# A change to a kernel

A Trainium2 kernel in raw Bass. Each change is traced through the code before it is run; then its result is given, and at the end why.

## The inputs

From the reference program:

~~~python
kernel_name = 'mk_seq_postln_d1_jaxref_r8_0fd8a5'
~~~

The reference program's inputs, by name, type and shape:

~~~text
L0_attn_x: float32 [32, 256, 128]
L0_attn_Ws: float32 [16, 128]
L0_attn_bs: float32 [16]
L0_attn_Wi: float32 [16, 128]
L0_attn_bi: float32 [16]
L0_attn_Wo: float32 [128, 16]
L0_attn_bo: float32 [128]
L0_attn_Wg: float32 [128, 128]
L0_attn_bg: float32 [128]
L0_attn_ln_w: float32 [128]
L0_attn_ln_b: float32 [128]
L0_attn_A: float32 [16, 16]
L0_ffn_gate_w: float32 [8, 128]
L0_ffn_gate_b: float32 [8]
L0_ffn_w1: float32 [8, 128, 176]
L0_ffn_b1: float32 [8, 176]
L0_ffn_w3: float32 [8, 128, 176]
L0_ffn_b3: float32 [8, 176]
L0_ffn_w2: float32 [8, 176, 128]
L0_ffn_b2: float32 [8, 128]
L0_ffn_sw1: float32 [128, 176]
L0_ffn_sb1: float32 [176]
L0_ffn_sw3: float32 [128, 176]
L0_ffn_sb3: float32 [176]
L0_ffn_sw2: float32 [176, 128]
L0_ffn_sb2: float32 [128]
~~~

## The kernel

This version passes the check below. Parts that the changes do not touch are left out, as marked.

~~~python
import concourse.bass as bass
from concourse import mybir
from contextlib import ExitStack
def rnn_gate_moe_block(nc, x, Ws, bs, Wi, bi, Wo, bo, Wg, bg, ln_w, ln_b, A,
                       gate_w, gate_b, w1, b1, w3, b3, w2, b2, sw1, sb1, sw3, sb3, sw2, sb2, out):
    fp32, bf16, int32 = mybir.dt.float32, mybir.dt.bfloat16, mybir.dt.int32
    ALU, ACT, AX = mybir.AluOpType, mybir.ActivationFunctionType, mybir.AxisListType
    B, S, D = x.shape
    N = A.shape[0]
    E, _, H = w1.shape
    P = 128
    STEPS = 16
    TOK = B * STEPS
    Q = TOK // P
    TILES = S // STEPS
    REST = H - P
    EPS = 1e-5
    FILLER, TAKEN = -2e30, -1e30
    ROUNDER = float(2 ** 23)
    EARLY = 10
    PAGE, HALF = 2 * P, 2
    PAGES = [-((E * (PAGE - 1) - 2 * TOK * EARLY) // PAGE)]
    PAGES.append((2 * TOK * TILES + E * (PAGE - 1)) // PAGE - PAGES[0])
    PHASES = (EARLY - 1, TILES - 1)
    STRIDE = TOK * TILES + PAGE
    ROW = D + 2
    DEST, GAIN = D, D + 1
    SLOTS_OUT = 2 * TOK * TILES
    W1A, W3A, WB, W2A, W2B, WIDE = 0, P, 2 * P, 3 * P, 4 * P, 5 * P
    BIAS = WB + REST
    REST3 = 64
    ONE, LARGE = 64, 64.0
    AT = dict(load=-56, in_stats=-44, in_rstd=-42, in_scale=-34, in_norm=-23, xnT=-18, xnT_out=-16, gate=-14, gate_out=-12, u=-4,
              ho=16, og=19, ogT=21, x1=23, mid_stats=25, mid_root0=26, mid_root1=27, mid_root2=28, mid_root3=29,
              mid_norm0=31, mid_norm1=33, second=34, x1T=36, x1T_out=38, logits=42, logits_out=43, shared=39)
    AT_OWN = {
        0: dict(AT, xnT=-19, xnT_out=-17, u=-10, gate=0, gate_out=2),
        1: dict(AT, in_norm=-17, xnT=-12, xnT_out=-11, u=-9, gate=-7, gate_out=-6),
        15: dict(AT, og=19, ogT=20, x1=21, mid_stats=22, mid_root0=23, mid_root1=23, mid_root2=24, mid_root3=24, mid_norm0=25,
                 mid_norm1=26, second=27, x1T=28, x1T_out=29, logits=31, logits_out=31)}
    GROUPS = [(0, 1), (2, 3), (4, 5), (6, 7), (8, 9), (10, 11), (12, 13), (14, 15)]
    ROUTE = dict(top=46, tanh=49, exp=51, score=54, best=56, take=60, choose=64, rank=73, place=75, weigh=77, count=77, table=78, scatter=77)
    ROUTE_LATE = {
        13: dict(top=46, tanh=47, exp=48, score=49, best=50, take=51, choose=52, rank=57, place=58, weigh=59, count=59, table=60, scatter=61),
        15: dict(top=33, tanh=33, exp=34, score=35, best=36, take=37, choose=38, rank=39, place=40, weigh=41, count=41, table=42, scatter=43)}
    PAD_AT, PAGES_FROM = 288, 250
    LOOK = 4
    NX, NW, NH, NY, NT, NE, NL, NG, NS, NP, NB = 10, 7, 3, 5, 5, 8, 5, 3, 3, 3, 4
    APART, FILL, AFTER, BETWEEN = 0, 0, 4, 3
    STAGES = ("T", "xT", "w3a", "w1a", "wb", "t3a", "za", "t3b", "zb", "silu", "down", "down_too", "out", "send")
    SPARSE = dict(zip(STAGES, (0, 0, 1, 2, 4, 2, 4, 8, 9, 12, 15, 16, 20, 21)))
    HOLE = dict(zip(STAGES, (0, 0, 1, 1, 2, 2, 3, 3, 4, 5, 7, 7, 9, 10)))
    DENSE = dict(zip(STAGES, (0, 0, 1, 1, 1, 1, 1, 1, 1, 1, 3, 3, 3, 4)))
    def at(what, k):
        return STEPS * k + AT_OWN.get(k, AT)[what]
    def routed(what, b):
        k = GROUPS[b][-1]
        return STEPS * k + ROUTE_LATE.get(k, ROUTE)[what]
    def event(what, n, after=0):
        found = [k for k in range(TILES) if at(what, k) == n - after]
        return found[0] if found else None
    def group(what, n):
        found = [b for b in range(len(GROUPS)) if routed(what, b) == n]
        return found[0] if found else None
    def group_of(k):
        return next(b for b, tiles in enumerate(GROUPS) if k in tiles)
    def closes(b):
        return GROUPS[b][-1] in PHASES
    def phase_of(b):
        return PHASES.index(GROUPS[b][-1])
    def lay_out_units():
        start = {at("shared", k): ("shared", k, 0) for k in range(TILES) if at("shared", k) < PAGES_FROM - 8}
        kept = [("shared", k, 1) for k in range(TILES)]
        kept += [("shared", k, 0) for k in range(TILES) if ("shared", k, 0) not in start.values()]
        for i, unit in enumerate(kept[:FILL]):
            start[PAGES_FROM - FILL + i] = unit
        among, behind = kept[FILL:len(kept) - AFTER], kept[len(kept) - AFTER:]
        n = PAGES_FROM
        for j in range(sum(PAGES)):
            start[n] = ("page", j, 0)
            n += 1
            if j % BETWEEN == BETWEEN - 1 and among:
                start[n] = among.pop(0)
                n += 1
        for unit in among + behind:
            start[n] = unit
            n += 1
        return [(n, *start[n]) for n in sorted(start)]
    UNITS = lay_out_units()
    UNIT_AT = {unit[0]: u for u, unit in enumerate(UNITS)}
    SHARED_UNIT = {unit[2:4]: u for u, unit in enumerate(UNITS) if unit[1] == "shared"}
    UNIT_OF_PAGE = {unit[2]: u for u, unit in enumerate(UNITS) if unit[1] == "page"}
    BASE_PAGE = [0, PAGES[0]]
    LATE = min(k for k in range(TILES) if at("x1T", k) >= STEPS * TILES)
    LATE_GROUP = min(b for b in range(len(GROUPS)) if routed("rank", b) > at("x1", LATE))
    HELD = [(at("x1T", k), at("x1T_out", k) + 1) for k in range(LATE)]
    HELD += [(routed("rank", b), routed("place", b)) for b in range(LATE_GROUP)]
    HELD += [(routed("count", b), routed("table", b)) for b in range(LATE_GROUP) if closes(b)]
    def lay_out_stages():
        slots, pages = [], []
        for n, kind, *rest in UNITS:
            pace = SPARSE if n < STEPS * (TILES - 1) else HOLE if n < PAGES_FROM else DENSE
            slot = {what: n + pace[what] for what in STAGES}
            if kind == "page":
                step = pace["xT"] - pace["T"]
                if slots:
                    slot["T"] = max(slot["T"], slots[-1]["xT"])
                if rest[0] >= NP:
                    slot["T"] = max(slot["T"], pages[-NP]["wb"] + 1 - step)
                while any(a < slot["T"] + step and slot["T"] < b or a == slot["T"] for a, b in HELD):
                    slot["T"] += 1
                slot["xT"] = max(slot["xT"], slot["T"] + step)
            if slots:
                old = slots[-1]
                if kind == "shared":
                    slot["T"] = slot["xT"] = old["xT"]
                slot["w3a"] = max(slot["w3a"], old["t3a"], slot["xT"] + (kind == "page"))
                slot["w3a"] = max(slot["w3a"], at("x1T_out", rest[0]) + 1) if kind == "shared" else slot["w3a"]
                slot["w1a"] = max(slot["w1a"], old["za"], slot["w3a"])
                slot["wb"] = max(slot["wb"], old["zb"])
                slot["wb"] = max(slot["wb"], slot["w1a"])
                slot["t3a"] = max(slot["t3a"], slot["w3a"])
                if len(slots) > 3:
                    slot["t3a"] = max(slot["t3a"], slots[-4]["silu"])
                slot["za"] = max(slot["za"], slot["t3a"], slot["w1a"], slots[-2]["silu"] if len(slots) > 1 else 0)
                slot["t3b"] = max(slot["t3b"], slot["wb"], slot["t3a"])
                slot["zb"] = max(slot["zb"], slot["t3b"], slot["za"])
                slot["silu"] = max(slot["silu"], slot["zb"], slots[-NH]["down_too"] if len(slots) >= NH else 0)
                slot["down"] = max(slot["down"], slot["silu"] + 1, old["out"] + 1)
                slot["down_too"] = max(slot["down_too"], slot["down"])
                slot["out"] = max(slot["out"], slot["down_too"])
                slot["send"] = max(slot["send"], slot["out"] + 1)
                for what in STAGES:
                    slot[what] = max(slot[what], old[what])
            slots.append(slot)
            if kind == "page":
                pages.append(slot)
        return slots
    SLOT = lay_out_stages()
    def stage(what, n):
        return [u for u, slot in enumerate(SLOT) if slot[what] == n]
    def units_at(n, *whats):
        return [u for u, slot in enumerate(SLOT) if any(slot[what] == n for what in whats)]
    def pages_at(what, n):
        return [(u, UNITS[u][2]) for u in stage(what, n) if UNITS[u][1] == "page"]
    def page_start(j):
        return UNITS[UNIT_OF_PAGE[j]][0]
    LOAD_AT = []
    for j in range(sum(PAGES)):
        n = page_start(j) - LOOK
        if j >= NW:
            n = max(n, SLOT[UNIT_OF_PAGE[j - NW]]["down_too"])
        if j >= NX:
            n = max(n, SLOT[UNIT_OF_PAGE[j - NX]]["send"])
        LOAD_AT.append(max(n, LOAD_AT[-1]) if LOAD_AT else n)
    SUM_AT = {k: SLOT[UNIT_OF_PAGE[sum(PAGES) - 1]]["send"] + 4 + 3 * k for k in range(TILES)}
    SUM_SLOT = {n: k for k, n in SUM_AT.items()}
    def summed(n, after):
        return SUM_SLOT.get(n - after)
    BEGIN, END = -48, max(SUM_AT.values()) + 14
    def scatters(n):
        found = []
        for b, tiles in enumerate(GROUPS):
            first = routed("scatter", b)
            rate = 2 if tiles[-1] in ROUTE_LATE else 1
            if n >= first:
                found += [(b, i) for i in range(2 * Q * len(tiles)) if n == first + i // rate]
        return found
    xv = x.rearrange("b (k tq q) d -> k b tq (q d)", tq=STEPS // Q, q=Q)
    ov = out.rearrange("b (k tq q) d -> k b tq (q d)", tq=STEPS // Q, q=Q)
    with ExitStack() as ctx:
        def sb(name, shape, dt=fp32):
            return ctx.enter_context(nc.sbuf_tensor(name, shape, dt))
        def pb(name, shape=(P, TOK)):
            return ctx.enter_context(nc.psum_tensor(name, list(shape), fp32))
        def sem(name):
            return ctx.enter_context(nc.semaphore(name))
        xs = nc.dram_tensor("xs", (E * STRIDE + PAGE, ROW), fp32).ap()
        ys = nc.dram_tensor("ys", (SLOTS_OUT + PAGE, D), fp32).ap()
        packed = nc.dram_tensor("packed", (E, P, WIDE), fp32).ap()
        ident = sb("ident", [P, P])
        neghalf = sb("neghalf", [P, Q])
        primer = sb("primer", [P, Q])
        root_a, root_b = sb("root_a", [P, Q]), sb("root_b", [P, Q])
        tri_f, tri = sb("tri_f", [P, P]), sb("tri", [P, P], bf16)
        ones = sb("ones", [P, P], bf16)
        region_i, region = sb("region_i", [P, E], int32), sb("region", [P, E], bf16)
        lower = sb("lower", [1, E, E])
        at_i, at_f = sb("at_i", [1, max(PAGES)], int32), sb("at_f", [1, max(PAGES)])
        start_i, start_f = sb("start_i", [1, E], int32), sb("start_f", [1, E])
        pad = sb("pad", [P, HALF, ROW])
        wp = [sb(f"wp{i}", [P, WIDE]) for i in range(NW)]
        passed, jump = ([wp[i][0:1, 0:PAGES[0] * E].rearrange("p (j e) -> p j e", e=E), sb(f"late{i}", [1, PAGES[1], E])] for i in range(2))
        xpT = [sb(f"xpT{i}", [D, PAGE]) for i in range(NP)]
        ws_t, wi_t, wsi_t = xpT[0][0:N, 0:D], xpT[0][0:N, D:2 * D], xpT[2][0:N, 0:D]
        wo_t = sb("wo_t", [D, N])
        vrow, vcol = xpT[2][0:32, D:2 * D], sb("vcol", [P, 32])
        brow = sb("brow", [4 * (E + 1), P])
        wg_t, gw_t, a_t = xpT[1][:, 0:D], xpT[1][0:E, D:2 * D], sb("a_t", [N, N])
        wsiT, woT, wgT, aT = sb("wsiT", [D, P]), sb("woT", [P, D]), sb("wgT", [D, D]), sb("aT", [P, P])
        gwT = sb("gwT", [D, E])
        bu, bgh = sb("bu", [N, 1]), sb("bgh", [D, 1])
        gb = sb("gb", [P, E])
        bgc, lnw, lnb = (vcol[:, i:i + 1] for i in range(3))
        bsc, bic = vcol[0:N, 3:4], vcol[0:N, 4:5]
        weights = sb("weights", [P, E + 1, WIDE])
        xt = [sb(f"xt{i}", [P, Q, D]) for i in range(NT)]
        xn = sb("xn", [P, Q, D])
        xnT = [sb(f"xnT{i}", [D, TOK]) for i in range(2)]
        gth = [sb(f"gth{i}", [D, TOK]) for i in range(NG)]
        hT = [sb(f"hT{i}", [P, TOK]) for i in range(2)]
        og = sb("og", [D, TOK])
        x1r = [sb(f"x1r{i}", [P, Q, D]) for i in range(2)]
        x1 = sb("x1", [P, NE * 2 * Q, ROW])
        x1T = [[sb(f"x1T{h}_{i}", [D, PAGE]) for i in range(n)] for h, n in enumerate((NS, TILES))]
        yb = [sb(f"yb{k}", [P, Q, D]) for k in range(TILES)]
        NORMS = {"in": 2, "mid": 2, "out": 3}
        stats = {w: [sb(f"stats_{w}{i}", [P, Q, 6]) for i in range(NORMS[w])] for w in NORMS}
        mv = {w: [sb(f"mv_{w}{i}", [P, Q, 2]) for i in range(NORMS[w])] for w in NORMS}
        ve = {w: [sb(f"ve_{w}{i}", [P, Q]) for i in range(NORMS[w])] for w in NORMS}
        rstd = {w: [sb(f"rstd_{w}{i}", [P, Q]) for i in range(NORMS[w])] for w in NORMS}
        shift = {w: [sb(f"shift_{w}{i}", [P, Q]) for i in range(NORMS[w])] for w in NORMS}
        J = 2 * Q
        lg = [sb(f"lg{i}", [P, J, E]) for i in range(2)]
        row = {w: sb(f"row_{w}", [P, J]) for w in ("max", "sum", "inv")}
        ex8 = {w: sb(f"ex8_{w}", [P, J, E]) for w in ("ls", "th", "den", "rec", "r1", "r2", "ex", "sc", "wt")}
        bz, taken = sb("bz", [P, J, 2 * E]), sb("taken", [P, J, 2 * E])
        top, best = sb("top", [P, J, 8]), sb("best", [P, J, 8])
        sel = sb("sel", [P, J, E], bf16)
        new = sb("new", [P, E])
        held = [sb(f"held{i}", [P, E], bf16) for i in range(2)]
        srow, both = sb("srow", [P, J, E]), sb("both", [P, J])
        place = sb("place", [P, 2, J])
        place_i = [sb(f"place_i{i}", [P, 2, J], int32) for i in range(NB)]
        hot, won = sb("hot", [P, 2, J, E]), sb("won", [P, 2, J, E])
        count, over, whole = sb("count", [1, E]), sb("over", [1, E]), sb("whole", [1, E])
        rounded, skip = sb("rounded", [1, E]), sb("skip", [1, E])
        prod, upto = sb("prod", [1, E, E]), sb("upto", [1, E])
        expert_f, first_f = sb("expert_f", [1, max(PAGES)]), sb("first_f", [1, max(PAGES)])
        end_f = sb("end_f", [1, E])
        page_expert = [sb(f"page_expert{c}", [1, PAGES[c]], int32) for c in range(2)]
        page_first = [sb(f"page_first{c}", [1, PAGES[c]], int32) for c in range(2)]
        page_end = sb("page_end", [1, E], int32)
        short, room, done, behind = sb("short", [1, E]), sb("room", [1, E]), sb("done", [1, E + 1]), sb("behind", [1, E])
        left = sb("left", [1, E])
        xp = [sb(f"xp{i}", [P, HALF, ROW]) for i in range(NX)]
# ... lines 247 to 251 left out
        FOLD = 3
# ... lines 253 to 256 left out
        pt, p1, p3, ph, py = pb("pt"), pb("p1"), pb("p3"), pb("ph"), pb("py")
        po = [pu[0], pu[1], pm, pt]
        def transposer(k):
            return pt if k < LATE else pu[k % 2]
        def ranker(b):
            return pt if b < LATE_GROUP else pu[LATE % 2]
# ... lines 263 to 297 left out
        def wait(eng, s, v):
            if v > 0:
                eng.wait_ge(s, v)
        def step_cols(t):
            tq, q = divmod(t, Q)
            return slice(q * P + tq, (q + 1) * P, STEPS // Q)
        def x1_rows(k, c):
            first = (k % NE) * 2 * Q + c * Q
            return x1[:, first:first + Q, 0:D]
        def summed_rows(i, q):
            return po[i % 4][:, q * D:(q + 1) * D] if q < FOLD else yo[i % 4][:, q, :]
        def kept_of(k):
            return len(range(k, APART - 1, -NE))
        def x1T_half(k, h):
            return x1T[h][k if h else k % NS][:, :]
        def scattered(b):
            return 16 * 2 * Q * len(GROUPS[b])
        TABLE, ROOT = 14, 10
        b_of_phase = [group_of(k) for k in PHASES]
        IDLE = {-19: 12, -10: 4}
        GUESS = float(0x5f3759df)
        def page_done(j):
            return 32 * (j // NY + 1)
        @block.sync
        def _(sp):
            def one_row(v):
                return v.rearrange("(a d) -> a d", a=1)
            def load_x(k):
                if k >= NT:
                    sp.wait_ge(v_ready, k - NT + 1)
                sp.dma_start(xt[k % NT][:, :, :].rearrange("p q d -> p (q d)"), xv[k]).then_inc(x_loaded[k % NT], 16)
# ... lines 329 to 351 left out
            def pads():
                sp.wait_ge(table_ready, 2)
                for e in range(0, E, 2):
                    end = sp.value_load(page_end[0:1, e:e + 1], min_val=e * STRIDE, max_val=e * STRIDE + TOK * TILES)
                    sp.dma_start(xs[bass.ds(end, PAGE), :].rearrange("(p h) f -> p (h f)", h=HALF),
                                 pad[:, :, :].rearrange("p h f -> p (h f)")).then_inc(pad_stored, 16)
# ... lines 358 to 377 left out
            for n in range(BEGIN, END):
# ... lines 379 to 381 left out
                if n == 14:
# ... lines 383 to 386 left out
                    sp.dma_start(xs[E * STRIDE:E * STRIDE + PAGE, :].rearrange("(p h) f -> p (h f)", h=HALF),
                                 pad[:, :, :].rearrange("p h f -> p (h f)")).then_inc(pad_stored, 16)
                if n == PAD_AT:
                    pads()
                for _, j, c in [load for load in loads if load[0] == n]:
# ... lines 392 to 403 left out
                if k is not None:
                    i = k
                    sp.wait_ge(normed["out"], i + 1)
                    sp.dma_start(ov[k], yn[i % 3][:, :, :].rearrange("p q d -> p (q d)")).then_inc(out_stored[i % 3], 16)
                k = event("second", n)
                if k is not None:
                    sp.wait_ge(normed["mid"], k + 1)
# ... lines 411 to 416 left out
        def _(g):
# ... lines 418 to 423 left out
            def constants():
                g.memset(bz[:, :, E:2 * E], FILLER)
                g.memset(best[:, :, 2:8], FILLER)
                g.memset(pad[:, :, 0:D], 0.0).then_inc(pad_made, 1)
                g.memset(pad[:, :, GAIN:ROW], 0.0).then_inc(pad_made, 1)
# ... lines 429 to 439 left out
            def rsqrt(w, turn):
                i = turn % NORMS[w]
                g.wait_ge(ve_ready[w], turn + 1)
                wait(g, normed[w], turn - NORMS[w] + 1)
                g.tensor_tensor(out=rstd[w][i][:, :], in0=ve[w][i][:, :], in1=neghalf[:, :], op=ALU.pow).then_inc(pool_r[w], 1)
            def scatter_in(b, i):
# ... lines 446 to 454 left out
                g.indirect_dma_start(out=xs[:, :],
                                     out_offset=bass.IndirectOffsetOnAxis(ap=place_i[b % NB][:, c, t * Q + q:t * Q + q + 1], axis=0),
                                     in_=x1[:, r, :], in_offset=None).then_inc(xs_scattered[b], 16)
            def scatter_out(j):
                g.wait_ge(evacuated, UNIT_OF_PAGE[j] + 1)
                for h in range(HALF):
                    g.indirect_dma_start(out=ys[:, :],
                                         out_offset=bass.IndirectOffsetOnAxis(ap=xp[j % NX][:, h, DEST:DEST + 1].bitcast(int32), axis=0),
                                         in_=yp[j % NY][:, h, :], in_offset=None,
                                         bounds_check=SLOTS_OUT - 1, oob_is_err=False).then_inc(y_scattered[j % NY], 16)
            for n in range(BEGIN, END):
# ... lines 466 to 468 left out
                if n == -12:
                    constants()
                k = event("second", n)
                if k is not None:
                    if k >= NE:
                        g.wait_ge(xs_scattered[group_of(k - NE)], scattered(group_of(k - NE)))
                    first = (k % NE) * 2 * Q
                    dest = x1[:, first:first + 2 * Q, DEST].bitcast(int32).rearrange("p (c q) -> p c q", c=2)
                    g.iota(dest, pattern=[[1, 2], [2, Q]], base=2 * TOK * k, channel_multiplier=2 * Q).then_inc(dest_made, 1)
                for b, i in scatters(n):
# ... lines 479 to 485 left out
        def _(act):
# ... lines 487 to 491 left out
            def normalize(w, turn, src, dst, groups):
                i = turn % NORMS[w]
                act.wait_ge(shift_ready[w], turn + 1)
                for q in groups:
                    ins = nc.scalar.activation(dst[:, q, :], src(q), ACT.Identity, scale=rstd[w][i][:, q:q + 1],
                                               bias=shift[w][i][:, q:q + 1])
                if groups[-1] == Q - 1:
                    ins.then_inc(normed[w], 1)
            def pads():
                act.wait_ge(table_ready, 2)
                for e in range(1, E, 2):
                    end = act.value_load(page_end[0:1, e:e + 1], min_val=e * STRIDE, max_val=e * STRIDE + TOK * TILES)
                    act.dma_start(xs[bass.ds(end, PAGE), :].rearrange("(p h) f -> p (h f)", h=HALF),
                                  pad[:, :, :].rearrange("p h f -> p (h f)")).then_inc(pad_stored, 16)
            def bias_of(u, col, height, base=0):
                if UNITS[u][1] == "shared":
                    return weights[base:base + height, E, BIAS + col:BIAS + col + 1]
                return wp[UNITS[u][2] % NW][base:base + height, BIAS + col:BIAS + col + 1]
            def third_a(u):
                wait(act, za_ready, u - 1)
                act.wait_ge(w3_ps, u + 1)
                nc.scalar.activation(t3a[u % 2][:, :], p3[:, 0:PAGE], ACT.Identity, bias=bias_of(u, 1, P)).then_inc(t3a_ready, 1)
            def third_b(u):
                wait(act, zb_ready, u - 1)
                act.wait_ge(wb_ps, u + 1)
                nc.scalar.activation(t3b[u % 2][:, :], ph[REST3:REST3 + REST, 0:PAGE], ACT.Identity,
                                     bias=bias_of(u, 3, REST, REST3)).then_inc(t3b_ready, 1)
            def silu(u):
                wait(act, down_ps, u - NH + 1)
                act.wait_ge(za_ready, u + 1)
                act.wait_ge(zb_ready, u + 1)
                nc.scalar.activation(hid[u % NH][:, :], z[u % 2][:, :], ACT.Silu).then_inc(hid_ready, 1)
            for n in range(BEGIN, END):
# ... lines 525 to 536 left out
                for h in range(2):
# ... lines 538 to 545 left out
                    if k is not None:
# ... lines 547 to 549 left out
                        if h:
                            ins.then_inc(gate_ready, 1)
                    k = event("x1T_out", n, h)
                    if k is not None:
                        act.wait_ge(x1T_ps, k + 1)
# ... lines 555 to 558 left out
                        if h:
                            ins.then_inc(x1T_ready, 1)
                if n == PAD_AT + 1:
                    pads()
                b = group("tanh", n)
                if b is not None:
                    act.wait_ge(route_step, 22 * b + 2)
# ... lines 566 to 588 left out
        def _(v):
            count_of = [0]
            def link(ins):
                count_of[0] += 1
                ins.then_inc(setup_dve, 1)
                v.wait_ge(setup_dve, count_of[0])
# ... lines 595 to 604 left out
            def sum_weights():
                v.wait_ge(state_weights_loaded, 16 * 4)
                link(tt(out=wsi_t[:, :], in0=ws_t[:, :], in1=wi_t[:, :], op=ALU.add))
            def state_weights():
                v.wait_ge(setup_tr, 1)
                t = p1
                link(nc.vector.tensor_copy(vcol[:, :], t[:, 320:352]))
                tt(out=bu[:, :], in0=bsc, in1=bic, op=ALU.add)
                nc.vector.tensor_scalar(out=bgh[:, :], in0=bgc, scalar1=0.5, scalar2=None, op0=ALU.mult)
                nc.vector.tensor_copy(wsiT[:, 0:N], t[:, 0:N])
                nc.vector.tensor_copy(wgT[:, :], t[:, 144:144 + D])
                nc.vector.tensor_copy(aT[0:N, 0:N], t[0:N, 272:272 + N]).then_inc(state_weights_ready, 1)
# ... lines 617 to 633 left out
            def expert_biases():
                v.wait_ge(weights_loaded, 16 * 14)
                v.wait_ge(setup_tr, 3)
                nc.vector.tensor_scalar(out=weights[ONE:ONE + 1, :, W2B:W2B + D], in0=weights[ONE:ONE + 1, :, W2B:W2B + D],
                                        scalar1=1.0 / LARGE, scalar2=None, op0=ALU.mult)
                nc.vector.tensor_copy(weights[:, :, BIAS:BIAS + 4],
                                      ph[:, 0:4 * (E + 1)].rearrange("p (r e) -> p e r", r=4)).then_inc(biases_ready, 1)
# ... lines 641 to 660 left out
            def scale(w, turn):
                i = turn % NORMS[w]
                v.wait_ge(pool_r[w], turn + 1)
                wait(v, normed[w], turn - NORMS[w] + 1)
                nc.vector.scalar_tensor_tensor(out=shift[w][i][:, :], in0=mv[w][i][:, :, 0], scalar=-1.0,
                                               in1=rstd[w][i][:, :], op0=ALU.mult, op1=ALU.mult).then_inc(shift_ready[w], 1)
# ... lines 667 to 681 left out
            def columns(b):
                return Q * len(GROUPS[b])
            def across(t):
                return t.unsqueeze(2).to_broadcast([P, t.shape[1], E])
            def chained(b, step):
                if step:
                    v.wait_ge(route_step, 22 * b + step)
            def route_top(b):
                j = columns(b)
                v.wait_ge(lg_ready, GROUPS[b][-1] + 1)
                nc.vector.tensor_reduce(out=row["max"][:, 0:j], in_=lg[b % 2][:, 0:j, :], op=ALU.max, axis=AX.X).then_inc(route_step, 1)
                chained(b, 1)
                tt(out=ex8["ls"][:, 0:j, :], in0=lg[b % 2][:, 0:j, :], in1=across(row["max"][:, 0:j]), op=ALU.subtract).then_inc(route_step, 1)
# ... lines 695 to 721 left out
            def route_best(b):
                j = columns(b)
                chained(b, 11)
                for i in range(j):
                    ins = nc.vector.max(out=top[:, i, :], in_=bz[:, i, 0:E])
                ins.then_inc(route_step, 1)
                chained(b, 12)
                nc.vector.tensor_copy(best[:, 0:j, 0:2], top[:, 0:j, 0:2]).then_inc(route_step, 1)
            def route_take(b):
                j = columns(b)
                chained(b, 13)
                for i in range(j):
                    ins = nc.vector.match_replace(out=taken[:, i, :], in_to_replace=best[:, i, :], in_values=bz[:, i, :], imm_value=TAKEN)
                ins.then_inc(route_step, 1)
            def route_choose(b):
# ... lines 737 to 750 left out
            def route_place(b):
# ... lines 752 to 756 left out
                chained(b, 18)
                nc.vector.tensor_reduce(out=place[:, 1, 0:j], in_=srow[:, 0:j, :], op=ALU.max, axis=AX.X)
                nc.vector.tensor_reduce(out=both[:, 0:j], in_=srow[:, 0:j, :], op=ALU.add, axis=AX.X).then_inc(route_step, 1)
                chained(b, 19)
                tt(out=place[:, 0, 0:j], in0=both[:, 0:j], in1=place[:, 1, 0:j], op=ALU.subtract).then_inc(route_step, 1)
                chained(b, 20)
                if b >= NB:
                    v.wait_ge(xs_scattered[b - NB], scattered(b - NB))
                nc.vector.tensor_copy(place_i[b % NB][:, :, 0:j], place[:, :, 0:j]).then_inc(place_ready, 1)
            def route_weigh(b):
                j = columns(b)
                for c in range(2):
                    ins = tt(out=hot[:, c, 0:j, :], in0=srow[:, 0:j, :], in1=across(place[:, c, 0:j]), op=ALU.is_equal)
                ins.then_inc(route_step, 1)
                chained(b, 21)
# ... lines 772 to 775 left out
                for c in range(2):
                    for t, k in enumerate(GROUPS[b]):
                        r = (k % NE) * 2 * Q + c * Q
                        ins = nc.vector.tensor_reduce(out=x1[:, r:r + Q, GAIN], in_=won[:, c, t * Q:(t + 1) * Q, :], op=ALU.add, axis=AX.X)
                ins.then_inc(gain_ready, 1)
            def table(c):
                def then(step):
                    v.wait_ge(table_step, TABLE * c + step)
                n = PAGES[c]
                v.wait_ge(count_ps, c + 1)
                nc.vector.tensor_copy(count[:, :], ranker(b_of_phase[c])[0:1, J * E:J * E + E]).then_inc(table_step, 1)
                then(1)
                nc.vector.tensor_scalar(out=over[:, :], in0=count[:, :], scalar1=1.0 / PAGE, scalar2=(2 * c - 1) * (PAGE - 1) / (2 * PAGE),
                                        op0=ALU.mult, op1=ALU.add).then_inc(table_step, 1)
                if c == 1:
                    tt(out=end_f[:, :], in0=count[:, :], in1=start_f[:, :], op=ALU.add).then_inc(table_step, 1)
                then(2 + c)
                nc.vector.tensor_scalar(out=whole[:, :], in0=over[:, :], scalar1=ROUNDER, scalar2=None, op0=ALU.add).then_inc(table_step, 1)
# ... lines 794 to 837 left out
            def packed_of(u):
                return weights[:, E, :] if UNITS[u][1] == "shared" else wp[UNITS[u][2] % NW][:, :]
            def gate_a(u):
                wait(v, hid_ready, u - 1)
                v.wait_ge(t3a_ready, u + 1)
                v.wait_ge(w1_ps, u + 1)
                nc.vector.scalar_tensor_tensor(out=z[u % 2][:, 0:PAGE], in0=p1[:, 0:PAGE], scalar=packed_of(u)[:, BIAS:BIAS + 1],
                                               in1=t3a[u % 2][:, :], op0=ALU.add, op1=ALU.mult).then_inc(za_ready, 1)
            def gate_b(u):
                v.wait_ge(t3b_ready, u + 1)
                nc.vector.scalar_tensor_tensor(out=z[u % 2][0:REST, PAGE:2 * PAGE], in0=ph[0:REST, 0:PAGE],
                                               scalar=packed_of(u)[0:REST, BIAS + 2:BIAS + 3],
                                               in1=t3b[u % 2][:, :], op0=ALU.add, op1=ALU.mult).then_inc(zb_ready, 1)
# ... lines 851 to 869 left out
            for n in range(BEGIN, END):
# ... lines 871 to 884 left out
                if n == 10:
                    expert_biases()
                k = event("og", n)
                if k is not None:
                    v.wait_ge(ho_ps, k + 1)
                    v.wait_ge(gate_ready, k + 1)
                    nc.vector.scalar_tensor_tensor(out=og[:, :], in0=gth[k % NG][:, :], scalar=1.0, in1=pu[k % 2][:, :],
                                                   op0=ALU.add, op1=ALU.mult).then_inc(og_ready, 1)
                k = event("x1", n)
                if k is not None:
                    v.wait_ge(ogT_ps, k + 1)
                    wait(v, normed["mid"], k - 1)
                    nc.vector.scalar_tensor_tensor(out=x1r[k % 2][:, :, :], in0=xt[k % NT][:, :, :], scalar=4.0,
                                                   in1=pu[k % 2][:, :].rearrange("p (q d) -> p q d", q=Q),
                                                   op0=ALU.mult, op1=ALU.add).then_inc(v_ready, 1)
                k = event("mid_stats", n)
                if k is not None:
                    v.wait_ge(v_ready, k + 1)
# ... lines 903 to 907 left out
                for h in range(2):
                    k = event(f"mid_norm{h}", n)
                    if k is not None:
# ... lines 911 to 920 left out
                        if h:
                            ins.then_inc(normed["mid"], 1)
                k = event("logits_out", n)
                if k is not None:
                    v.wait_ge(lg_ps, k + 1)
                    b = group_of(k)
                    t = GROUPS[b].index(k)
                    nc.vector.tensor_copy(lg[b % 2][:, t * Q:(t + 1) * Q, :],
                                          pm[:, 0:Q * E].rearrange("p (q e) -> p q e", q=Q)).then_inc(lg_ready, 1)
                for what, part in (("top", route_top), ("exp", route_exp), ("score", route_score), ("best", route_best),
                                   ("take", route_take), ("choose", route_choose), ("place", route_place), ("weigh", route_weigh)):
                    b = group(what, n)
                    if b is not None:
                        part(b)
                b = group("table", n)
                if b is not None and closes(b):
                    table(phase_of(b))
                for u in stage("out", n):
                    result(u)
# ... lines 940 to 967 left out
        def _(pe):
# ... lines 969 to 976 left out
            def other_weights():
                pe.wait_ge(out_weights_loaded, 16 * 3)
                nc.tensor.transpose(p3[0:N, 16:16 + D], wo_t[:, :], ident[:, :])
                nc.tensor.transpose(p3[:, 288:288 + E], gw_t[:, :], ident[0:E, 0:E]).then_inc(setup_tr, 1)
                pe.wait_ge(biases_loaded, 16 * 8)
                nc.tensor.transpose(ph[:, 0:4 * (E + 1)], brow[:, :], ident[0:4 * (E + 1), 0:4 * (E + 1)]).then_inc(setup_tr, 1)
            def four_transposes(bank, src, s):
                for q in range(Q):
                    ins = nc.tensor.transpose(bank[:, q * P:(q + 1) * P], src(q), ident[:, :])
                ins.then_inc(s, 1)
            def rank(b):
                groups = Q * len(GROUPS[b])
                pe.wait_ge(held_ready, b + 1)
# ... lines 990 to 1004 left out
            def unit_of(u):
                kind, a, g = UNITS[u][1:4]
                if kind == "shared":
                    return weights[:, E, :], x1T_half(a, g)
                return wp[a % NW][:, :], xpT[a % NP][:, :]
            def up_w3(u):
                kind, a = UNITS[u][1:3]
                w, src = unit_of(u)
                if u == 0:
                    pe.wait_ge(biases_ready, 1)
                if kind == "shared":
                    pe.wait_ge(x1T_ready, a + 1)
                else:
                    pe.wait_ge(wp_loaded[a % NW], 16 * (a // NW + 1))
                    pe.wait_ge(xpT_ready, a + 1)
                wait(pe, t3a_ready, u)
                nc.tensor.matmul(p3[:, 0:PAGE], w[:, W3A:W3A + P], src, start=True, stop=True).then_inc(w3_ps, 1)
            def up_w1(u):
                w, src = unit_of(u)
                wait(pe, za_ready, u)
                nc.tensor.matmul(p1[:, 0:PAGE], w[:, W1A:W1A + P], src, start=True, stop=True).then_inc(w1_ps, 1)
            def up_rest(u):
                w, src = unit_of(u)
                wait(pe, zb_ready, u)
                nc.tensor.matmul(ph[:, 0:PAGE], w[:, WB:WB + P], src, start=True, stop=True).then_inc(wb_ps, 1)
            def down(u, h):
                w = unit_of(u)[0]
                wait(pe, evacuated, u)
                pe.wait_ge(hid_ready, u + 1)
                o = py[:, h * D:(h + 1) * D]
                nc.tensor.matmul(o, hid[u % NH][:, h * P:(h + 1) * P], w[:, W2A:W2A + D], start=True, stop=False)
                ins = nc.tensor.matmul(o, hid[u % NH][:, PAGE + h * P:PAGE + (h + 1) * P], w[:, W2B:W2B + D], start=False, stop=True)
                if h == HALF - 1:
                    ins.then_inc(down_ps, 1)
            def first_after(what, then, k):
                return sum(at(what, i) < at(then, k) for i in range(TILES))
            def transposer_free(n):
                wait(pe, x1T_ready, sum(at("x1T", k) < n for k in range(LATE)))
                wait(pe, place_ready, sum(routed("rank", b) < n for b in range(LATE_GROUP)))
                if any(routed("count", b) < n for b in range(LATE_GROUP) if closes(b)):
                    pe.wait_ge(table_step, 1)
                wait(pe, xpT_ready, sum(slot["T"] < n for slot, unit in zip(SLOT, UNITS) if unit[1] == "page"))
            def late_bank_free(n):
                pe.wait_ge(v_ready, LATE + 1)
                if at("x1T", LATE) < n:
                    pe.wait_ge(x1T_ready, LATE + 1)
                wait(pe, place_ready, sum(routed("rank", b) < n for b in range(len(GROUPS))))
            def hold_clock(times):
                for _ in range(times):
                    nc.tensor.matmul(py[:, 0:PAGE], ones[:, :], ones[:, :].unsqueeze(1).to_broadcast([P, HALF, P]), start=True, stop=True)
# ... lines 1055 to 1070 left out
            for n in range(BEGIN, END):
# ... lines 1072 to 1087 left out
                if k is not None:
                    pe.wait_ge(normed["in"], k + 1)
                    wait(pe, lg_ready, first_after("logits", "xnT", k))
                    wait(pe, gate_ready, first_after("gate", "xnT", k))
                    four_transposes(pm, lambda q: xn[:, q, :], xnT_ps)
# ... lines 1093 to 1116 left out
                if k is not None:
                    nc.tensor.matmul(pu[k % 2][:, PAGE:TOK], woT[:, :], hT[k % 2][:, PAGE:TOK], start=True, stop=True).then_inc(ho_ps, 1)
                k = event("ogT", n)
                if k is not None:
                    pe.wait_ge(og_ready, k + 1)
                    four_transposes(pu[k % 2], lambda q: og[:, q * P:(q + 1) * P], ogT_ps)
                k = event("x1T", n)
                if k is not None:
                    pe.wait_ge(normed["mid"], k + 1)
# ... lines 1126 to 1131 left out
                    four_transposes(transposer(k), lambda q: x1_rows(k, 0)[:, q, :], x1T_ps)
                k = event("logits", n)
                if k is not None:
                    pe.wait_ge(x1T_ready, k + 1)
                    pe.wait_ge(gate_ready, first_after("gate", "logits", k))
                    wait(pe, lg_ready, k)
                    for q in range(Q):
                        ins = nc.tensor.matmul(pm[:, q * E:(q + 1) * E], x1T_half(k, q // HALF)[:, q % HALF * P:(q % HALF + 1) * P], gwT[:, :],
                                               start=True, stop=True, skip_group_check=True)
                    ins.then_inc(lg_ps, 1)
                b = group("rank", n)
                if b is not None:
                    if b < LATE_GROUP:
                        transposer_free(n)
                    else:
                        late_bank_free(n)
                    rank(b)
                b = group("count", n)
                if b is not None and closes(b):
                    if b < LATE_GROUP:
# ... lines 1152 to 1173 left out
_INS = ["x", "Ws", "bs", "Wi", "bi", "Wo", "bo", "Wg", "bg", "ln_w", "ln_b", "A"]
_FFN = ["gate_w", "gate_b", "w1", "b1", "w3", "b3", "w2", "b2", "sw1", "sb1", "sw3", "sb3", "sw2", "sb2"]
def kernel(**inputs):
# ... lines 1177 to 1182 left out
    for name in [f"L0_attn_{n}" for n in _INS] + [f"L0_ffn_{n}" for n in _FFN]:
        a = _np.ascontiguousarray(inputs[name])
        arrays[f"in_{name}"] = a
        args.append(nc.dram_tensor(f"in_{name}", a.shape, _mybir.dt.from_np(a.dtype), kind="ExternalInput").ap())
    shape = arrays["in_L0_attn_x"].shape
    args.append(nc.dram_tensor("out", shape, _mybir.dt.float32, kind="ExternalOutput").ap())
# ... lines 1189 to 1192 left out
~~~

## The check

Each version is built for the chip and then run in the instruction-level simulator with its race detector on. The run must end, and the outputs must be finite and agree with the reference within bounds. A version can fail by a data race, a semaphore race, a deadlock, NaN or inf, wrong values, a read of memory that it has not written, or a refusal by the build. The simulator fills memory that was never written with NaN and refuses most reads of bytes that still belong to an earlier tile.

## Change 1, to the kernel above

~~~diff
--- before.py
+++ after.py
@@ -36,14 +36,17 @@
     AT_OWN = {
         0: dict(AT, xnT=-19, xnT_out=-17, u=-10, gate=0, gate_out=2),
         1: dict(AT, in_norm=-17, xnT=-12, xnT_out=-11, u=-9, gate=-7, gate_out=-6),
-        15: dict(AT, og=19, ogT=20, x1=21, mid_stats=22, mid_root0=23, mid_root1=23, mid_root2=24, mid_root3=24, mid_norm0=25,
-                 mid_norm1=26, second=27, x1T=28, x1T_out=29, logits=31, logits_out=31)}
+        14: dict(AT, x1=23, mid_stats=24, mid_root0=25, mid_root1=25, mid_root2=26, mid_root3=26, mid_norm0=27, mid_norm1=28,
+                 second=29, x1T=29, x1T_out=30, logits=33, logits_out=33),
+        15: dict(AT, og=18, ogT=19, x1=20, mid_stats=20, mid_root0=21, mid_root1=21, mid_root2=22, mid_root3=22, mid_norm0=23,
+                 mid_norm1=24, second=24, x1T=25, x1T_out=26, logits=28, logits_out=28)}
     GROUPS = [(0, 1), (2, 3), (4, 5), (6, 7), (8, 9), (10, 11), (12, 13), (14, 15)]
     ROUTE = dict(top=46, tanh=49, exp=51, score=54, best=56, take=60, choose=64, rank=73, place=75, weigh=77, count=77, table=78, scatter=77)
     ROUTE_LATE = {
-        13: dict(top=46, tanh=47, exp=48, score=49, best=50, take=51, choose=52, rank=57, place=58, weigh=59, count=59, table=60, scatter=61),
-        15: dict(top=33, tanh=33, exp=34, score=35, best=36, take=37, choose=38, rank=39, place=40, weigh=41, count=41, table=42, scatter=43)}
-    PAD_AT, PAGES_FROM = 288, 250
+        11: dict(top=46, tanh=48, exp=50, score=52, best=54, take=56, choose=59, rank=65, place=67, weigh=70, count=70, table=71, scatter=71),
+        13: dict(top=44, tanh=45, exp=46, score=46, best=47, take=47, choose=48, rank=49, place=50, weigh=50, count=50, table=50, scatter=52),
+        15: dict(top=28, tanh=28, exp=29, score=29, best=30, take=30, choose=31, rank=32, place=32, weigh=33, count=33, table=33, scatter=34)}
+    PAD_AT, PAGES_FROM = 276, 250
     LOOK = 4
     NX, NW, NH, NY, NT, NE, NL, NG, NS, NP, NB = 10, 7, 3, 5, 5, 8, 5, 3, 3, 3, 4
     APART, FILL, AFTER, BETWEEN = 0, 0, 4, 3
~~~

### Trace

1. The diff, hunk by hunk.
   - `AT_OWN[14]` is new. It moves tile 14's second half: PE transposes, ACT copies, DVE stats and norms, and logits in `pm`.
   - `AT_OWN[15]` moves tile 15 earlier, from `og` to `logits_out`.
   - `ROUTE_LATE` gains 11 and rewrites 13 and 15. This touches `route_step`, `place_ready`, the ranking bank, and the scatter rate of group 5.
   - `PAD_AT` goes from 288 to 276, moving the `pads()` DMAs on SP and ACT.
   - Derived values also depend on these numbers: `LATE`, `LATE_GROUP`, `HELD`, `SLOT`, `LOAD_AT`.

2. Absolute steps.
   - Tile 14 (base 224): x1 247, stats 248, roots 249 to 250, norms 251 and 252, second and x1T 253, x1T_out 254 and 255, logits and logits_out 257.
   - Tile 15 (base 240): og 258, ogT 259, x1 and stats 260, roots 261 to 262, norms 263 and 264, second 264, x1T 265, x1T_out 266 and 267, logits and logits_out 268.
   - Each producer is at or before its consumer. x1 and stats at 260 are both DVE, printed in that order, with `v.wait_ge(v_ready, k + 1)` between them. Tile 15's logits copy and `route_top` share 268, and `logits_out` comes first in the DVE loop.

3. Routing order.
   - Group 5 (base 176): top 222, choose 235, rank 241, place 243, weigh 246, scatter 247.
   - Group 6 (base 208): top 252, tanh 253, exp and score 254, best and take 255, choose 256, rank 257, place and weigh 258, scatter 260.
   - Group 7 (base 240): top and tanh 268, exp and score 269, best and take 270, choose 271, rank and place 272, weigh, count and table 273, scatter 274.
   - `route_step` uses thresholds 22*b + step, so groups must not interleave. Group 4 weighs at 221, before 222. Group 5 weighs at 246, before 252. Group 6 weighs at 258, before 268. Equal steps follow the DVE tuple order exp, score, best, take, choose, place, weigh. The counts stay aligned.

4. Does the x1 ring survive? Tile 14 reuses tile 6's rows. Group 3 scatters at 189 to 204, and Pool waits for `xs_scattered[3]` before the iota at 253. Group 5 now issues two scatters a step, 247 to 254, still 16 in all, so `scattered(b)` is unchanged. The `x1r` ring has `wait(v, normed["mid"], k - 1)`. These places close.

5. Can pads or page loads block SP? With TOK = 512 (one bank), Q = 4, and E = 8 from the shape of `w1`, `PAGES` is [33, 38]. Page 33 starts at 250 + 33 + 11 = 294, so its load is no earlier than 290. Pads run at 276 and 277, after table(1) at 273, and `pads()` waits for `table_ready` 2. The pad rows begin at `page_end`, past the scattered rows. No cycle is visible.

6. Derived banks.
   - Before, at(x1T,14) = 260, so `LATE` = 14, and group 5's rank at 249 exceeds 247, so `LATE_GROUP` = 5. After, at(x1T,14) = 253 < 256, so `LATE` = 15. The bound is x1(15) = 260, and the ranks are 241, 257 and 272, so `LATE_GROUP` = 7.
   - Tile 14's transpose and the ranks of groups 5 and 6 therefore move into `pt`. Rank 7 moves to `pu[1]`.
   - For `pu[1]`, `late_bank_free(272)` waits for `v_ready` 16, `x1T_ready` 16 and `place_ready` 7. That covers ogT(15), x1T(15) and earlier ranks.

7. `pt` is now shared between late tile work and pages, which begin at 250. Formerly the last `HELD` interval ended at 247. New intervals past 247 are (253, 255) for tile 14 and (257, 258) for rank 6. All three paces give `T` and `xT` the same offset, so `step` = 0 and the loop excludes 253 <= T < 255 and T = 257.

8. Hand run of `lay_out_stages`. Unit starts are p0 250, p1 251, p2 252, shared 253, p3 254, p4 255, p5 256, shared 257, p6 258.
   - p0, p1, p2: T = 250, 251, 252, with wb 251, 252, 253.
   - Shared: T is inherited as 252, with no page transpose.
   - p3: T starts at 254. 253 < 254 < 255 holds, so it becomes 255, and xT = 255.
   - p4: max(255, previous xT 255, p1.wb + 1 = 253) = 255. `HELD` does not reject 255.
   - p5: 256. p6: 258.
   Two pages transpose at n = 255. In the old layout no interval touched the pages, and at one unit a step the ring terms never bind, so each page had its own T. This collision is new.

9. Does a wait separate them? The printed guard for `pt` is
   `wait(pe, xpT_ready, sum(slot["T"] < n for slot, unit in zip(SLOT, UNITS) if unit[1] == "page"))`.
   At n = 255 it gives 3 for both pages: p0, p1, p2. p3 is not counted, because 255 < 255 is false. Calling it again before p4 adds no wait for p3's evacuation. `xpT` is distinct (slots 0 and 1), but `pt` is a single bank. Using its other half would not help: the Trainium skill's PSUM page says PE writes and ACT or DVE reads in one bank and quadrant collide even at disjoint columns.

10. Could a later wait save it? `up_w3` waits for `xpT_ready, a + 1`, but both pages have w3a = 256, after both transposes. An extra per-page wait could exist only in the PE lines left out around the page transpose, and the evacuating code is also left out. The printed helper alone leaves p4's write unordered with p3's copy.

11. Do other same-step pairs cycle? p3 and p4 share w3a 256. PE's second w3 waits for p3's `t3a_ready`, which ACT can give from p3's w3. w1 waits for p3's za, whose inputs exist. `t3a` and `z` alternate, and downs stay at 257 and 258. No loop shows. p6 at 258 waits for place(6) at 258 on DVE. That cycles only if DVE evacuates p6 before `route_place`, which the omitted lines would decide.

12. Weighing. Tile, route and pad movements close, as far as their waits are printed. The strongest fault is p3 and p4 both transposing into `pt` at 255 behind a guard that counts only T < 255. The expected first failure is a race or bank conflict between p4's PE write and p3's copy out. A pass would need a per-page wait in the omitted lines, and a same-step cycle is less likely.

Verdict before the run: it fails with a data race (chance of passing: 36 in 100).

### Result

The version passed the check.

## Why change 1 passed

A near version deadlocked:

~~~text
DeadlockException: Deadlock detected!
simulate(): machine quiescent with 18 timeline(s) still parked — deadlock:
  Core 0: DVE waits for an instruction of its own.
  Core 0: DVE is stuck at I-7488 (TensorTensor, kernel.py:696): route_step (Sem171) is 131 and must be >= 133. DVE I-7488 (TensorTensor, kernel.py:696) would add 1, but DVE is stuck at it; 44 more instructions would add to it.
  Core 0: PE is stuck at I-10340 (Matmult, kernel.py:1027): za_ready (Sem213) is 13 and must be >= 14. DVE I-7492 (TensorScalarPtr, kernel.py:846) would add 1, but comes 2 instructions after I-7488, where DVE is stuck; 89 more instructions would add to it.
[cut]
~~~

From that version to this one:

~~~diff
--- before.py
+++ after.py
@@ -44,4 +44,5 @@
     ROUTE = dict(top=46, tanh=49, exp=51, score=54, best=56, take=60, choose=64, rank=73, place=75, weigh=77, count=77, table=78, scatter=77)
     ROUTE_LATE = {
+        11: dict(top=46, tanh=48, exp=50, score=52, best=54, take=56, choose=59, rank=65, place=67, weigh=70, count=70, table=71, scatter=71),
         13: dict(top=44, tanh=45, exp=46, score=46, best=47, take=47, choose=48, rank=49, place=50, weigh=50, count=50, table=50, scatter=52),
         15: dict(top=28, tanh=28, exp=29, score=29, best=30, take=30, choose=31, rank=32, place=32, weigh=33, count=33, table=33, scatter=34)}
~~~

The closest break is the shared `route_step` counter. Each group makes 22 increments, and `chained` waits for `22 * b + step`, so group 6 may start only after group 5's last increment.

Without the entry for 11, group 5 uses `ROUTE` at base 176: place at 251, weigh at 253. Group 6's top is at 252 (208 + 44). DVE therefore enters `route_top(6)` with 22*5 + 20 = 130. Its reduce makes 131, and `chained(b, 1)` asks for 133. The missing two come from `route_weigh(5)`, behind it on the same queue. The message gives exactly 131 and 133 at a TensorTensor, which fits the subtract in `route_top`. PE's wait on `za_ready` follows from the stuck DVE.

The line `11: dict(... weigh=70 ...)` puts group 5's weigh at 246, before 252. Group 6 then starts from 132, and its first increment makes 133. Before the change, group 6's top was at 254, just after weigh at 253. Other margins hold: group 4 weighs at 221 before 222, group 6 at 258 before 268. The rule comes from the code and the message.

On a chip. No chip run of this version is shown, and a pass in the simulator leaves that open.

The trace in hindsight. Steps 8 to 10 and 12 carried the wrong forecast. The slot arithmetic is sound: p3 and p4 both get T = 255, and `slot["T"] < n` counts neither. From `wait(pe, xpT_ready, sum(slot["T"] < n ...` step 9 assumed that this helper is the whole guard for each page transpose. The printed part shows a call of it only before `rank(b)`, and neither the page transpose nor the waits before it, so it establishes a tight place, not an unordered pair. Steps 10 and 12 conceded that a per-page wait could stand in the omitted lines. The simulator found no race; the particular line that orders p3's copy before p4's write is not shown.

Step 3 had the decisive check, "Group 5 weighs at 246, before 252", and it was right. It did not compare this with the default 253, which would have marked the 11 entry as the line that everything rests on. Step 11's possible p6 cycle did not occur in the run.

To carry over. When a schedule change moves stages that share one cumulative counter, compare each group's last increment with the next group's first one on the same queue. A helper whose call before the access in question is not printed shows a narrow margin, not a race.
